# A change to a kernel

A Trainium2 kernel in raw Bass. Each change is traced through the code before it is run; then its result is given, and at the end why.

## The inputs

From the reference program:

~~~python
kernel_name = 'mk_sandwich_d2_jaxref_r8_a190e8'
~~~

The reference program's inputs, by name, type and shape:

~~~text
L0_attn_x: float32 [4, 1024, 128]
L0_attn_norm_w: float32 [128]
L0_attn_norm_b: float32 [128]
L0_attn_qkv_w: float32 [384, 128]
L0_attn_qkv_b: float32 [384]
L0_attn_proj_w: float32 [128, 128]
L0_attn_proj_b: float32 [128]
L0_ffn_w_up: float32 [512, 128]
L0_ffn_w_down: float32 [128, 512]
L1_attn_Wq: float32 [128, 128]
L1_attn_bq: float32 [128]
L1_attn_Wk: float32 [128, 128]
L1_attn_bk: float32 [128]
L1_attn_Wv: float32 [128, 128]
L1_attn_bv: float32 [128]
L1_attn_Wo: float32 [128, 128]
L1_attn_bo: float32 [128]
L1_ffn_Wg: float32 [128, 24]
L1_ffn_W1: float32 [24, 128, 512]
L1_ffn_b1: float32 [24, 512]
L1_ffn_W2: float32 [24, 512, 128]
L1_ffn_b2: float32 [24, 128]
L1_ffn_ln_hid_w: float32 [4, 512]
L1_ffn_ln_hid_b: float32 [4, 512]
L1_ffn_ln_out_w: float32 [128]
L1_ffn_ln_out_b: float32 [128]
~~~

## The kernel

This version passes the check below. Parts that the changes do not touch are left out, as marked.

~~~python
from contextlib import ExitStack
import numpy as np
import concourse.bass as bass
from concourse import mybir
F32 = mybir.dt.float32
BF16 = mybir.dt.bfloat16
I32 = mybir.dt.int32
ALU = mybir.AluOpType
ACT = mybir.ActivationFunctionType
AX = mybir.AxisListType
P = 128
B, L, D = 4, 1024, 128
T = B * L // P
TB = L // P
FF = 512
FC = FF // P
CH = 512
# ... lines 18 to 20 left out
HEADS, HD = 16, 8
NQ = HEADS // 4
class Chain:
    def __init__(self, engine, sem):
        self.engine, self.sem, self.n = engine, sem, 0
    def mark(self, op):
        op.then_inc(self.sem, 1)
        self.n += 1
        return op
    def wait(self):
        self.engine.wait_ge(self.sem, self.n)
    def run(self, op):
        self.mark(op)
        self.wait()
# ... lines 35 to 38 left out
def finish_stats(nc, chain, st, mean, vn, t1, t2, n=D):
# ... lines 40 to 45 left out
def clear_semaphores(pool, R):
    for s in R.pop("used", ()):
        pool.sem_clear(s)
# ... lines 49 to 52 left out
    for _ in range(3):
# ... lines 54 to 58 left out
        sb = lambda n, s, d=F32: ctx.enter_context(nc.sbuf_tensor(n, s, d))
        pb = lambda n: ctx.enter_context(nc.psum_tensor(n, [P, 512], F32))
        used = []
        sem = lambda n: used.append(ctx.enter_context(nc.semaphore(n))) or used[-1]
        X, ident, ones = R["X"], R["ident"], R["ones"]
# ... lines 64 to 69 left out
        rows = sb("a_rows", [1, 3, P])
        rows2 = sb("a_rows2", [1, 2, P])
        bvf = sb("a_bvf", [P, 1])
        st = sb("a_st", [P, T, 6])
# ... lines 74 to 85 left out
        pT = [pb("a_pt0"), pb("a_pt1")]
        pG, pR, pS, pM = pb("a_pg"), pb("a_pr"), pb("a_ps"), pb("a_pm")
# ... lines 88 to 96 left out
        r_mm, r_done, b_read = sem("r_mm"), sem("r_done"), sem("b_read")
        t1_mm, t1_done, s_mm, nm_done, exp_done, w_done = (sem(n) for n in (
            "t1_mm", "t1_done", "s_mm", "nm_done", "exp_done", "w_done"))
        m_mm, m_done, n_mm, n_done = sem("m_mm"), sem("m_done"), sem("n_mm"), sem("n_done")
        o_mm, o_read, abs_done, abs_mm = sem("o_mm"), sem("o_read"), sem("abs_done"), sem("abs_mm")
        r_ready, ln_done, nmr_done, y_done = sem("r_ready"), sem("ln_done"), sem("nmr_done"), sem("y_done")
        vs, ps = sem("a_vec"), sem("a_pool")
        block = ctx.enter_context(nc.Block())
        @block.sync
        def _(sp):
            for b in range(B):
                sp.dma_start(X[:, b * TB:(b + 1) * TB, :],
                             A["x"][b * L:(b + 1) * L, :].rearrange("(t p) d -> p t d", p=P)).then_inc(x_in[b], 16)
# ... lines 110 to 148 left out
        def _(pool):
            nc.gpsimd.memset(R["c_eps"], EPS).then_inc(ones_done, 1)
            nc.gpsimd.memset(R["c_eps2"], EPS * EPS).then_inc(ones_done, 1)
            nc.gpsimd.memset(R["c_ln_eps"], LN_EPS).then_inc(ones_done, 1)
            nc.gpsimd.memset(ones[:], 1.0).then_inc(ones_done, 1)
            nc.gpsimd.memset(Z[:, :, D:D + 1], 1.0).then_inc(ones_done, 1)
            nc.gpsimd.memset(ident[:], 0.0).then_inc(ps, 1)
            pool.wait_ge(ps, 1)
            nc.gpsimd.affine_select(out=ident[:], in_=ident[:], compare_op=ALU.not_equal, fill=1.0,
                                    base=0, pattern=[[-1, P]], channel_multiplier=1).then_inc(ident_done, 1)
            for b in range(B):
                pool.wait_ge(r_ready, b + 1)
                for t in range(b * TB, (b + 1) * TB):
                    y = nc.gpsimd.tensor_scalar(Y[:, t, :], X[:, t, :], mean[:, t:t + 1], r1[:, t:t + 1],
                                                ALU.subtract, ALU.mult)
                y.then_inc(ln_done, 1)
            for b in range(B - 1):
                tb = slice(b * TB, (b + 1) * TB)
                pool.wait_ge(y_done, b + 1)
                nc.gpsimd.tensor_tensor(X[:, tb, :], X[:, tb, :], Y[:, tb, :], ALU.add).then_inc(ps, 1)
            pool.wait_ge(ps, B)
# ... lines 170 to 367 left out
def feed_forward(nc, R, A):
    with ExitStack() as ctx:
        sb = lambda n, s, d=F32: ctx.enter_context(nc.sbuf_tensor(n, s, d))
        pb = lambda n: ctx.enter_context(nc.psum_tensor(n, [P, 512], F32))
        used = []
        sem = lambda n: used.append(ctx.enter_context(nc.semaphore(n))) or used[-1]
        X, ident, ones = R["X"], R["ident"], R["ones"]
        Z = sb("f_z", [P, T, D])
        ZT = sb("f_zt", [P, B * L])
        H = sb("f_h", [P, 2, FC, CH])
        SQ = sb("f_sq", [P, 3, FC, CH])
        O = sb("f_o", [P, T, D])
        st = sb("f_st", [P, T, 6])
        mean, v128, r1, r2, t1, t2, ssq, mean2, q1, q2, nmr = (sb(f"f_s{i}", [P, T]) for i in range(11))
        PARTS = (slice(0, 3 * TB), slice(3 * TB, T))
        pT = [pb("f_pt0"), pb("f_pt1")]
# ... lines 384 to 388 left out
        up_mm, h_done, sq_done, down_mm, o_read = (sem(n) for n in (
            "up_mm", "h_done", "sq_done", "down_mm", "o_read"))
# ... lines 391 to 393 left out
        vs, ps = sem("f_vec"), sem("f_pool")
        block = ctx.enter_context(nc.Block())
# ... lines 396 to 433 left out
        def _(pool):
            clear_semaphores(pool, R)
            for k in range(NCH):
                pool.wait_ge(sq_done, FC * (k + 1))
                nc.gpsimd.tensor_tensor(SQ[:, k % 3, 0:2, :], SQ[:, k % 3, 0:2, :], SQ[:, k % 3, 2:4, :], ALU.add
                                        ).then_inc(ps, 1)
                pool.wait_ge(ps, k + 1)
                nc.gpsimd.tensor_tensor(SQ[:, k % 3, 0, :], SQ[:, k % 3, 0, :], SQ[:, k % 3, 1, :], ALU.add
                                        ).then_inc(sqs_done, 1)
            pool.wait_ge(u2_done, 1)
            nc.gpsimd.tensor_tensor(X[:, 2 * TB:3 * TB, :], X[:, 2 * TB:3 * TB, :], Z[:, 2 * TB:3 * TB, :], ALU.add
                                    ).then_inc(ps, 1)
            for b in range(2):
                tb = slice(b * TB, (b + 1) * TB)
                pool.wait_ge(u_done, b + 1)
                nc.gpsimd.tensor_tensor(X[:, tb, :], X[:, tb, :], Z[:, tb, :], ALU.add).then_inc(ps, 1)
            pool.wait_ge(ps, NCH + 3)
# ... lines 451 to 527 left out
        def _(pe):
# ... lines 529 to 544 left out
            def down(k):
# ... lines 546 to 548 left out
                for j in range(4):
                    for f in range(FC):
                        last = mm(pD[k % 2][:, j * P:(j + 1) * P], H[:, k % 2, f, j * P:(j + 1) * P],
                                  R["down_t"][:, f * P:(f + 1) * P], start=f == 0, stop=f == FC - 1)
                last.then_inc(down_mm, 1)
            def sums(k):
# ... lines 555 to 557 left out
                for j in range(4):
                    last = mm(pQ[k % 2][:, j:j + 1], SQ[:, k % 3, 0, j * P:(j + 1) * P], ones[:, 0:1],
# ... lines 560 to 576 left out
SCALE = float(HD) ** -0.5
MAX_SHIFT = 20.0
SPLIT_Q = (0, 0, 0, 1, 1, 2)
SPLIT_K = (0, 1, 2, 0, 1, 0)
RUNS = ((0, 3), (3, 2), (5, 1))
ROW_SHIFT = 8 * len(SPLIT_Q)
ROWS_QK = ROW_SHIFT + 3
def load_queries(queue, S, Q, b, c, ts, sem):
    for a in range(2):
        src = S["q"][b, a, :, :, ts].rearrange("g (r n h) t -> (g r) n h t", n=NQ, h=2)[:, c, :, :]
        queue.dma_start(Q[64 * a:64 * a + ROW_SHIFT, :, :], src).then_inc(sem, 16)
def load_keys(queue, S, K, b, c, sem):
    for a in range(2):
        for g, count in RUNS:
            src = S["k"][b, a, 0:count, :, :].rearrange("s (r n h) t -> (s r) n h t", n=NQ, h=2)[:, c, :, :]
            queue.dma_start(K[64 * a + 8 * g:64 * a + 8 * (g + count), :, :], src).then_inc(sem, 16)
def load_shifts(queue, S, Q, b, c, ts, sem):
    for a in range(2):
        queue.dma_start(Q[64 * a + ROW_SHIFT:64 * a + ROWS_QK, :, :], S["sh"][b, :, 8 * a + 2 * c:8 * a + 2 * c + 2, ts]
                        ).then_inc(sem, 16)
DMAS_Q = 2
DMAS_K = 2 * len(RUNS)
UNITS = B * NQ
def second_projections(nc, R, A, S):
    with ExitStack() as ctx:
        sb = lambda n, s, d=F32: ctx.enter_context(nc.sbuf_tensor(n, s, d))
        pb = lambda n: ctx.enter_context(nc.psum_tensor(n, [P, 512], F32))
# ... lines 604 to 609 stand in the diff
        wv = sb("b_wv", [P, P])
        bab = sb("b_bab", [P, 4])
        bv = sb("b_bv", [P, P])
        cs = sb("b_cs", [P, 2, L])
# ... lines 614 to 626 stand in the diff
        pA = [pb("b_pa0"), pb("b_pa1")]
# ... lines 628 to 639 stand in the diff
        block = ctx.enter_context(nc.Block())
        @block.sync
        def _(sp):
            for dst, src in ((wab, "w_ab"), (wv, "wv1_t"), (bab, "b_ab"), (cs, "cos_sin"), (blk, "head_sum")):
                sp.dma_start(dst[:], A[src]).then_inc(w_in, 16)
            sp.dma_start(bv[:], A["bv1"].partition_broadcast(P)).then_inc(w_in, 16)
# ... lines 646 to 652 stand in the diff
                sp.wait_ge(mid_done, i + 1)
                for a in range(2):
                    rows = slice(64 * a, 64 * a + 64)
                    if w == 0:
                        for run, (g, count) in enumerate(RUNS):
                            sp.dma_start(S["q"][b, a, g:g + count, :, ts].rearrange("g p t -> p g t"),
                                         parts[rows, slot(i), run:run + 1, ts].broadcast_to([64, count, CH])
                                         ).then_inc(part_out[slot(i)], 16)
                    else:
                        sp.dma_start(S["k"][b, a, :, :, ts].rearrange("s p t -> p s t"), parts[rows, slot(i), :, ts]
# ... lines 663 to 677 stand in the diff
                tb = slice(b * TB, (b + 1) * TB)
                act.wait_ge(var_done, b + 1)
                nc.scalar.activation(r1[:, tb], v128[:, tb], ACT.Sqrt, bias=R["c_eps"],
                                     scale=1.0 / D).then_inc(std_done, 1)
            def zt(k):
# ... lines 683 to 690 stand in the diff
                nc.scalar.copy(N2[:, w, k * CH:(k + 1) * CH], pN[32 * w:32 * w + HEADS, :]).then_inc(n_read, 1)
            def mid(i):
                act.wait_ge(r_done, i + 1)
                nc.scalar.copy(part(i, 1), r[:, i % 2, :]).then_inc(mid_done, 1)
# ... lines 695 to 721 left out
        def _(pool):
            clear_semaphores(pool, R)
            nc.gpsimd.memset(pad[:], 0.0).then_inc(pad_done, 1)
            def last_part(i):
                pool.wait_ge(mid_done, i + 1)
                nc.gpsimd.tensor_tensor(part(i, 2), r[:, i % 2, :], part(i, 1),
                                        ALU.subtract).then_inc(lo_done, 1)
            for i in range(2 * NCH):
                pool.wait_ge(ab_read, 2 * i + 2)
                if i >= 2:
                    pool.wait_ge(sq_done, i - 1)
                    pool.wait_ge(r_done, i - 1)
                nc.gpsimd.tensor_tensor(q[:, i % 2, :], ta[:, i % 2, :], tb_[:, i % 2, :], ALU.add).then_inc(q_done, 1)
                if i >= 2:
                    last_part(i - 2)
            last_part(2 * NCH - 2)
            last_part(2 * NCH - 1)
        @block.vector
        def _(v):
# ... lines 741 to 755 left out
            def rotate(i):
# ... lines 757 to 763 left out
                nc.vector.scalar_tensor_tensor(tb_[:, i % 2, :], pB[i % 2][:], bab[:, 2 * w + 1:2 * w + 2],
                                               cs[:, 1, t0:t0 + CH], ALU.add, ALU.mult).then_inc(ab_read, 1)
            def value(k):
                v.wait_ge(v_mm, k + 1)
                nc.vector.tensor_tensor(
# ... lines 769 to 771 left out
                    ALU.add).then_inc(v_read, 1)
            def remainder(i):
                v.wait_ge(hi_done, i + 1)
                if i >= 2:
                    v.wait_ge(mid_done, i - 1)
                    v.wait_ge(lo_done, i - 1)
                nc.vector.tensor_tensor(r[:, i % 2, :], q[:, i % 2, :], part(i, 0),
                                        ALU.subtract).then_inc(r_done, 1)
# ... lines 780 to 793 stand in the diff
            rotate(0)
            value(0)
            for i in range(2 * NCH):
# ... lines 797 to 803 left out
                remainder(i)
                if i % 4 == 1 and b < B:
# ... lines 806 to 818 stand in the diff
        def _(pe):
            mm = nc.tensor.matmul
# ... lines 821 to 827 left out
            def norms(i):
                q0 = 32 * (i % 2)
                if i >= 2:
                    pe.wait_ge(n_read, i - 1)
                pe.wait_ge(sq_done, i + 1)
# ... lines 833 to 835 left out
            for k in range(NCH):
                pe.wait_ge(zt_done, k + 1)
                for w in range(2):
# ... lines 839 to 844 left out
                    if w == 0:
                        if k >= 1:
                            pe.wait_ge(v_read, k)
                        for j in range(4):
                            last = mm(pV[:, j * P:(j + 1) * P], ZT[:, (4 * k + j) * P:(4 * k + j + 1) * P], wv[:],
                                      start=True, stop=True)
                        last.then_inc(v_mm, 1)
# ... lines 852 to 856 left out
            norms(2 * NCH - 1)
            pe.wait_ge(n_read, 2 * NCH)
# ... lines 859 to 938 stand in the diff
NX = 4
TH = TB // 2
LATE = ((6, 0, 0), (8, 1, 0), (22, 2, 1), (25, 3, 1))
RING = 3
# ... lines 943 to 951 left out
BUFFER = {slot: n % RING for n, slot in enumerate(SLOTS)}
GR = 4
GT = T // GR
NE = 24
CAP = -(-2 * GT * P // NE)
ROWS = 96
EB = 4
NB = NE // EB
TPB = 3
NT = NB * TPB
NXS = 4
FLIGHT = 4
EARLY = 6
# ... lines 965 to 978 left out
def gather(nc, R, k, dst, rows, idx, op=ALU.bypass):
    if k >= FLIGHT:
        landed(nc.gpsimd, R, k - FLIGHT)
    nc.gpsimd.indirect_dma_start(dst, None, rows, bass.IndirectOffsetOnAxis(ap=idx, axis=0),
                                 compute_op=op).then_inc(R["landed"][k % FLIGHT], 16)
# ... lines 984 to 988 left out
class Room:
    def __init__(self, *parts):
        self.parts, self.used = parts, [0] * len(parts)
    def take(self, *shape, dtype=F32):
        n = int(np.prod(shape))
        words = n if dtype in (F32, I32) else n // 2
        k = next(i for i, ap in enumerate(self.parts) if self.used[i] + words <= ap.shape[-1])
        flat = self.parts[k][:, self.used[k]:self.used[k] + words]
        self.used[k] += words
        if dtype != F32:
            flat = flat.bitcast(dtype)
        names = "abcd"[:len(shape)]
        return flat.rearrange("p (" + " ".join(names) + ") -> p " + " ".join(names), **dict(zip(names, shape)))
class Routes:
    def __init__(self, room, buffers):
        self.HOT = [room.take(2 * GT, ROWS) for _ in range(buffers)]
        self.PAY = [room.take(2 * GT, 3, NE) for _ in range(buffers)]
        self.LP = room.take(2 * GT, 2, NE)
        self.M = room.take(2 * GT, 2, NE, dtype=BF16)
        self.PF = room.take(2, GT + 1, 2 * NE, dtype=BF16)
        self.p2, self.valid, self.sl, self.row, self.low, self.base, self.g = (room.take(2 * GT, 2) for _ in range(7))
        self.zs, self.gs = room.take(2 * GT), room.take(2 * GT)
        self.VAL = room.take(2 * GT, 2, 3)
        self.tok_i, self.tok = room.take(2 * GT, dtype=I32), room.take(2 * GT)
        self.pos_i, self.pos = room.take(ROWS, dtype=I32), room.take(ROWS)
        self.MAP = room.take(3, NB, EB)[0:ROWS]
        self.Mt = self.M.rearrange("p (h i) k e -> p h i (k e)", h=2)
# ... lines 1016 to 1028 left out
    def __init__(self, nc, v, c, R, W, pair):
        self.nc, self.v, self.c, self.R, self.W, self.pair = nc, v, c, R, W, pair
        flat = lambda ap: ap.rearrange("p h b r k -> p (h b r) k")[:, 2 * GT * pair:2 * GT * (pair + 1)]
        self.EX, self.eidx, self.quarter, self.take = (flat(R["EX"]), flat(R["eidx"]), flat(R["quarter"]),
                                                       R["take"][:, 2 * GT * pair:2 * GT * (pair + 1), :])
# ... lines 1034 to 1097 left out
        nc, R, MAP = self.nc, self.R, self.W.MAP
# ... lines 1099 to 1107 left out
        nc, R = self.nc, self.R
# ... lines 1109 to 1118 left out
    last = mm(o[:, NE:2 * NE], R["onesb"], W.PF[:, h % 2, GT, 0:NE], start=False, stop=True)
# ... lines 1120 to 1124 left out
        last = nc.tensor.matmul(bank[0:ROWS, 0:3 * NE], W.HOT[h % n][:, m, :], W.PAY[h % n][:, m, :, :].rearrange("p q e -> p (q e)"),
                                start=m == 0, stop=m == 2 * GT - 1)
# ... lines 1127 to 1131 left out
        last = nc.tensor.matmul(bank[ROWS:P, j * 3 * NB:(j + 1) * 3 * NB], R["ident"][0:ROWS, 32 * j:32 * j + 32],
                                W.MAP[:, :, :, EB - 1], start=True, stop=True)
    last.then_inc(R["last_mm"], 1)
def late_products(nc, pe, R, OT, k, i, bank):
# ... lines 1136 to 1139 left out
    for j in range(TH):
        if i % 2 == 0:
            last = nc.tensor.transpose(bank[:, j * P:(j + 1) * P], (R["O"], None, R["SO"])[i][:, j, :], R["ident"][:])
        if i == 1:
            last = nc.tensor.matmul(bank[:, j * P:(j + 1) * P], OT[:, j * P:(j + 1) * P], R["wo"][:], start=True, stop=True)
        if i == 3:
            last = nc.tensor.matmul(bank[:, j * NE:(j + 1) * NE], OT[:, j * P:(j + 1) * P], R["wg"][:], start=True, stop=True)
    last.then_inc(R["late_mm"], 1)
class LateChain:
    def __init__(self, nc, v, c, R, OT, banks):
        self.nc, self.v, self.c, self.R, self.OT, self.banks = nc, v, c, R, OT, banks
        self.st, self.top, self.ix, self.low, self.LG = (R[n] for n in ("l_st", "l_top", "l_ix", "l_low", "l_lg"))
        self.mean, self.v128, self.r1, self.t1, self.t2 = R["l_small"]
    def read(self, p, i):
        nc, R = self.nc, self.R
# ... lines 1155 to 1177 left out
    def output_normed(self):
        SO = self.R["SO"]
# ... lines 1180 to 1184 left out
        x = self.R["X"][:, self.tiles(p), :]
# ... lines 1186 to 1192 left out
    def choices(self, p):
        nc, c, R = self.nc, self.c, self.R
# ... lines 1195 to 1209 left out
        last = nc.vector.tensor_copy(R["quarter"][:, hs, b, :, :], grouped(self.low[:]))
        if b < B - 1:
            c.run(last)
        else:
            last.then_inc(R["ex_ready"], 1)
            self.v.wait_ge(R["ex_ready"], p // B + 1)
def second_scores(nc, R, A, S):
# ... lines 1217 to 1224 stand in the diff
        rec = sb("s_rec", [P, 4, 4])
        OT = sb("s_ot", [P, CH])
        wsum = sb("s_wsum", [P, NE])
        iota_i = sb("s_iota", [P, NE], I32)
        O, W1, W2 = R["O"], R["W1"], R["W2"]
        room = Room(W2[:, EARLY:NE].rearrange("p e c d -> p (e c d)"))
        W = Routes(room, 2)
        bf, bd = room.take(FF + D), room.take(FF + D)
        bsum = room.take(1)
        pS = [ctx.enter_context(nc.psum_tensor(f"s_ps{i}", [P, 2 * CH], F32)) for i in range(RING)]
        acc = [ctx.enter_context(nc.psum_tensor(f"s_acc{i}", [P, CH], F32)) for i in range(2)]
# ... lines 1236 to 1247 stand in the diff
        def over_halves(engine, half):
            half(0, True)
            with engine.Fori(1, UNROLLED) as k:
                half(k, False)
            for k in range(UNROLLED, HB):
# ... lines 1253 to 1278 stand in the diff
                    token_rows(sp, R, n // NQ - 1)
            sp.wait_ge(split_done, 6)
            sp.wait_ge(R["rows_done"], 2)
# ... lines 1282 to 1292 stand in the diff
                        act.wait_ge(scores, k * (2 * G) + (2 * g + pair + 1))
                        if pair == 0 and (g >= 4 or not first):
                            act.wait_ge(av_done, k * G + (g - 3))
                        nc.scalar.activation(E[g % 4][:, 2 * pair:2 * pair + 2, :],
                                             pS[BUFFER["score", 2 * g + pair]][:].rearrange("p (a s) -> p a s", a=2),
                                             ACT.Exp, scale=SCALE).then_inc(exp_done, 1)
            half(0, True)
            with act.Fori(1, UNROLLED) as k:
                half(k, False)
            exponents(nc, act, R, 0)
            with act.Fori(UNROLLED, HB) as k:
                half(k, False)
        @block.gpsimd
        def _(pool):
# ... lines 1307 to 1314 left out
            pool.wait_ge(c_done, 2)
            nc.gpsimd.tensor_copy(R["iota"], iota_i[:]).then_inc(c_done, 1)
# ... lines 1317 to 1322 stand in the diff
                nc.gpsimd.affine_select(out=I3[:], in_=I3[:], compare_op=ALU.not_equal, fill=1.0, base=-32 * q,
                                        pattern=[[-1, NE]], channel_multiplier=1).then_inc(one_done, 1)
# ... lines 1325 to 1327 left out
            nc.gpsimd.tensor_tensor(bd, bf, BS[:], ALU.subtract).then_inc(split_done, 1)
# ... lines 1329 to 1332 left out
            nc.gpsimd.tensor_tensor(bd[64:P, :], bd[64:P, :], BS[64:P, :], ALU.subtract).then_inc(split_done, 1)
# ... lines 1334 to 1344 left out
        @block.vector
        def _(v):
# ... lines 1347 to 1352 stand in the diff
                nc.vector.tensor_copy(V4[n % 2][:, :, :, 0:HD],
                                      R["V"][:, n // NQ % B * NQ + n % NQ, :, :].rearrange("p t (h e) -> p t h e", h=4)
# ... lines 1355 to 1426 left out
        def _(pe):
# ... lines 1428 to 1440 left out
                if what == "late":
                    pe.wait_ge(R["late_read"], k * NX + (i + 1 - NX))
# ... lines 1443 to 1450 stand in the diff
                    rows = slice(64 * a, 64 * a + ROWS_QK)
                    last = nc.tensor.matmul(pS[BUFFER["score", 2 * g + pair]][:, a * CH:(a + 1) * CH],
                                            K[c % 2][rows, pair, j * P:(j + 1) * P],
                                            Q[c % 2][rows, pair, :], start=True, stop=True)
                last.then_inc(scores, 1)
            def av(k, first, g):
                c, hu, j = g // TB, g // TB, g % TB
                if j == 0:
                    pe.wait_ge(v_staged, k * NQ + (c + 1))
# ... lines 1460 to 1462 left out
                for h in range(4):
                    last = nc.tensor.matmul(acc[hu % 2][32 * h:32 * h + 32, :], V4[c % 2][:, j, h, :],
                                            E[g % 4][:, h, :], start=j == 0, stop=j == TB - 1)
                last.then_inc(av_done, 1)
            def transposes(k, first, hu):
                pe.wait_ge(acc_read, k * HU + (hu + 1))
                for t in range(4):
                    last = nc.tensor.transpose(output_bank(hu % HU)[:, t * P:(t + 1) * P],
# ... lines 1471 to 1501 left out
            def half(k, first):
                unrolled = isinstance(k, int) and k >= UNROLLED
                for g in range(G):
# ... lines 1505 to 1514 left out
                    for step, i, halves in LATE:
                        if g == step and not first:
                            pe.wait_ge(o_done, k * HU + halves)
                            buffer_free(k, first, ("late", i))
# ... lines 1519 to 1524 stand in the diff
            transposes(HB - 1, False, HU - 1)
def token_rows(sp, R, p):
# ... lines 1527 to 1530 left out
    sp.dma_start(R["x_rows"][t:t + TH].rearrange("t p d -> p t d"), R["X"][:, t:t + TH, :]).then_inc(R["x_saved"], 16)
def expert_layers(nc, R, A, DR):
    with ExitStack() as ctx:
        sb = lambda n, s, d=F32: ctx.enter_context(nc.sbuf_tensor(n, s, d))
        pb = lambda n: ctx.enter_context(nc.psum_tensor(n, [P, 512], F32))
        sem = lambda n: ctx.enter_context(nc.semaphore(n))
# ... lines 1537 to 1546 stand in the diff
        GA = quarters[0:NGA]
        places = [q.rearrange("p (t d) -> p t d", d=D) for q in quarters]
        base = lambda h, half, i: places[(0 if h == GR - 1 else NGA) + 2 * i + half]
        YN, XO = (lambda h, half: base(h, half, 0)), (lambda h, half: base(h, half, 1))
        spare = X[:].rearrange("p t d -> p (t d)")
# ... lines 1552 to 1554 left out
        OT = space.take(CH)
# ... lines 1556 to 1573 left out
        vs = sem("e_vec")
        block = ctx.enter_context(nc.Block())
# ... lines 1576 to 1582 left out
        def _(sp):
# ... lines 1584 to 2029 left out
def build(nc, A, out):
    with ExitStack() as ctx:
        sb = lambda n, s, d=F32: ctx.enter_context(nc.sbuf_tensor(n, s, d))
        consts = sb("consts", [P, 8])
        R = {
            "X": sb("x_res", [P, T, D]), "ident": sb("ident", [P, P]), "ones": sb("ones", [P, P]),
            "c_eps": consts[:, 0:1], "c_eps2": consts[:, 1:2], "c_ln_eps": consts[:, 2:3],
        }
        with nc.sbuf_tensor("up_t", [P, FF], F32) as R["up_t"], nc.sbuf_tensor("down_t", [P, FF], F32) as R["down_t"]:
            first_attention(nc, R, A)
            feed_forward(nc, R, A)
        flag = sb("flag", [1, 8], I32)
        R["flag"] = flag[0:1, 0:1]
        R["V"] = sb("v_all", [P, UNITS, TB, 32])
# ... lines 2044 to 2051 stand in the diff
        R["landed"] = [ctx.enter_context(nc.semaphore(f"landed{i}")) for i in range(FLIGHT)]
        R["W1"], R["W2"] = sb("w_1", [P, NE, FF]), sb("w_2", [P, NE, FC, D])
        R["x_tokens"] = [nc.dram_tensor(f"x_tokens{i}", (T // 2, P, D), F32, kind="Internal").ap() for i in range(2)]
# ... lines 2055 to 2060 left out
        R["take"], R["lnh"] = sb("take", [P, T, 2], I32), sb("ln_hid", [P, 2, GR, FC])
# ... lines 2062 to 2069 left out
        DR = {"out": out,
              "h": [nc.dram_tensor(f"h_rows{h}", (NT, P, FF), F32, kind="Internal").ap() for h in range(GR)],
              "y": [nc.dram_tensor(f"y_rows{h}", (NE, ROWS, D), F32, kind="Internal").ap() for h in range(GR)]}
        second_scores(nc, R, A, S)
        expert_layers(nc, R, A, DR)
def layout(inputs):
# ... lines 2076 to 2078 left out
    got = {
# ... lines 2080 to 2088 left out
    a2, dim, n, pair = np.meshgrid(range(2), range(8), range(4), range(2), indexing="ij")
    head = (4 * n + 2 * pair + a2).ravel()
# ... lines 2091 to 2094 left out
    got["w_ab"] = f(np.stack([a["L1_attn_" + w][r].T for w, _, r in order], axis=1))
    got["b_ab"] = f(np.stack([a["L1_attn_" + c][r] for _, c, r in order], axis=1))
    inv = (np.float32(1) / np.power(np.float32(10000), np.arange(0, HD, 2, dtype=np.float32) / np.float32(HD)))
    angle = np.outer(np.arange(L, dtype=np.float32), inv).astype(np.float32)
# ... lines 2099 to 2105 stand in the diff
    got["bo"] = f(a["L1_attn_bo"])
    got["w_gate"] = f(a["L1_ffn_Wg"])
    got["w1"] = f(a["L1_ffn_W1"])
    got["w2"] = f(a["L1_ffn_W2"])
# ... lines 2110 to 2116 left out
def kernel(**inputs):
# ... lines 2118 to 2121 left out
    A = {k: nc.dram_tensor(f"in_{k}", z.shape, mybir.dt.from_np(z.dtype), kind="ExternalInput").ap()
# ... lines 2123 to 2127 left out
~~~

## The check

Each version is built for the chip and then run in the instruction-level simulator with its race detector on. The run must end, and the outputs must be finite and agree with the reference within bounds. A version can fail by a data race, a semaphore race, a deadlock, NaN or inf, wrong values, a read of memory that it has not written, or a refusal by the build. The simulator fills memory that was never written with NaN and refuses most reads of bytes that still belong to an earlier tile. The race detector takes semaphore waits and drains, with what follows from them, as order. Queue order serves between TensorE's matmuls and transposes, except in the row-tile case below; on another engine it does not order a compute instruction's write after an earlier compute instruction's read, whatever the distance. It also counts as data races, when nothing orders them, two engines on one PSUM bank and 32-partition quadrant, reads included; two matmuls from different row tiles of one tiling mode into one bank and quadrant; and two Pool instructions in which different Q7 cores both read or both write the same 16 partitions, the cores being counted from each operand's start partition. A wait on an engine's compute instruction covers its earlier compute instructions. Most reads of SBUF or PSUM bytes last written under another tensor's name are refused, padding included.

## Change 1, to the kernel above

~~~diff
--- before.py
+++ after.py
@@ -604,6 +604,8 @@
         used = []
         sem = lambda n: used.append(ctx.enter_context(nc.semaphore(n))) or used[-1]
         X, ident = R["X"], R["ident"]
+        parts = sb("b_parts", [P, 4, 3, L], BF16)
+        sh, pad = sb("b_sh", [HEADS, B, L], BF16), sb("b_pad", [HEADS, L], BF16)
         Z = sb("b_z", [P, T, D])
         ZT = sb("b_zt", [P, B * L])
         wab = sb("b_wab", [P, 4, P])
@@ -614,13 +616,9 @@
         blk = sb("b_blk", [P, HEADS], BF16)
         ta, tb_, q, r = (sb(f"b_{n}", [P, 2, CH]) for n in ("ta", "tb", "q", "r"))
         sq = sb("b_sq", [P, 2, CH], BF16)
-        parts = sb("b_parts", [P, 4, 3, L], BF16)
         N2 = sb("b_n2", [HEADS, 2, B * L])
-        m2 = sb("b_m2", [HEADS, L])
-        sh = sb("b_sh", [HEADS, B, L], BF16)
-        kmax, mmax = sb("b_kmax", [HEADS, B]), sb("b_mmax", [HEADS, B])
+        top = sb("b_top", [HEADS, 2, B])
         ok = sb("b_ok", [HEADS, 2])
-        pad = sb("b_pad", [HEADS, L], BF16)
         st = sb("b_st", [P, T, 6])
         mean, v128, r1, t1, t2 = (sb(f"b_s{i}", [P, T]) for i in range(5))
         pT = [pb("b_pt0"), pb("b_pt1")]
@@ -628,12 +626,12 @@
         pB = [pb("b_pb0"), pb("b_pb1")]
         pN, pV = pb("b_pn"), pb("b_pv")
         (w_in, var_done, std_done, z_done, zt_mm, zt_done, ab_mm, ab_read, q_done, hi_done, r_done, mid_done,
-         lo_done, sq_done, n_mm, n_read, v_mm, v_read, m2_done, sh_done, m_done, pad_done, sh_out,
+         lo_done, sq_done, n_mm, n_read, v_mm, v_read, kmax_done, sh_done, pad_done,
          ok_done, ok_mm) = (sem("b_" + n) for n in (
              "w_in", "var_done", "std_done", "z_done", "zt_mm", "zt_done", "ab_mm", "ab_read", "q_done", "hi_done",
-             "r_done", "mid_done", "lo_done", "sq_done", "n_mm", "n_read", "v_mm", "v_read", "m2_done", "sh_done",
-             "m_done", "pad_done", "sh_out", "ok_done", "ok_mm"))
-        part_out = [sem(f"b_part_out{i}") for i in range(4)]
+             "r_done", "mid_done", "lo_done", "sq_done", "n_mm", "n_read", "v_mm", "v_read", "kmax_done", "sh_done",
+             "pad_done", "ok_done", "ok_mm"))
+        part_out, shift_out, pad_out = R["part_out"], R["shift_out"], R["pad_out"]
         vs = sem("b_vec")
         slot = lambda i: 2 * (i // 4 % 2) + i % 2
         part = lambda i, n: parts[:, slot(i), n, (i // 2 % 2) * CH:(i // 2 % 2 + 1) * CH]
@@ -646,7 +644,16 @@
             sp.wait_ge(pad_done, 1)
             for b in range(B):
                 for s in range(1, 3):
-                    sp.dma_start(S["sh"][b, s], pad[:]).then_inc(sh_out, 16)
+                    sp.dma_start(S["sh"][b, s], pad[:]).then_inc(pad_out, 16)
+            for i in range(2):
+                for a in range(2):
+                    sp.dma_start(R["K"][i][64 * a + ROW_SHIFT:64 * a + ROWS_QK, :, :],
+                                 A["minus_ones"].rearrange("s (h t) -> s h t", h=2)).then_inc(R["ones_in"], 16)
+            def first_unit(c):
+                for i in range(2):
+                    sp.wait_ge(part_out[i], 2 * 16 * (6, 2)[i])
+                load_queries(sp, S, R["Q"][c], 0, c, slice(0, CH), R["qk_in"][c])
+                load_keys(sp, S, R["K"][c], 0, c, R["qk_in"][c])
             def parts_row(i):
                 b, w, ts = i // 4, i % 2, slice(i // 2 % 2 * CH, (i // 2 % 2 + 1) * CH)
                 sp.wait_ge(lo_done, i + 1)
@@ -663,15 +670,14 @@
                                      ).then_inc(part_out[slot(i)], 16)
             def shift_row(b):
                 sp.wait_ge(sh_done, b + 1)
-                sp.dma_start(S["sh"][b, 0], sh[:, b, :]).then_inc(sh_out, 16)
+                sp.dma_start(S["sh"][b, 0], sh[:, b, :]).then_inc(shift_out[b], 16)
             for i in range(2 * NCH):
                 parts_row(i)
                 if i % 4 == 3 and i >= 7:
                     shift_row(i // 4 - 1)
+                if i in (8, 10):
+                    first_unit(i // 2 - 4)
             shift_row(B - 1)
-            sp.wait_ge(sh_out, B * 3 * 16)
-            for i in range(4):
-                sp.wait_ge(part_out[i], B // 2 * 2 * 16 * (6, 2)[i % 2])
         @block.scalar
         def _(act):
             def std(b):
@@ -683,8 +689,9 @@
                 act.wait_ge(zt_mm, k + 1)
                 nc.scalar.copy(ZT[:, k * CH:(k + 1) * CH], pT[k % 2][:]).then_inc(zt_done, 1)
             def shift(b):
-                act.wait_ge(m2_done, b + 1)
-                nc.scalar.activation(m2[:], m2[:], ACT.Sqrt).then_inc(m_done, 1)
+                act.wait_ge(kmax_done, b + 1)
+                nc.scalar.activation(sh[:, b, :], N2[:, 0, b * L:(b + 1) * L], ACT.Sqrt,
+                                     scale=top[:, 1, b:b + 1]).then_inc(sh_done, 1)
             def norms(i):
                 k, w = i // 2, i % 2
                 act.wait_ge(n_mm, i + 1)
@@ -780,14 +787,8 @@
             def bounds(b):
                 tb = slice(b * L, (b + 1) * L)
                 v.wait_ge(n_read, 4 * b + 4)
-                c.run(nc.vector.tensor_reduce(kmax[:, b:b + 1], N2[:, 1, tb], AX.X, ALU.max))
-                if b >= 1:
-                    v.wait_ge(sh_done, b)
-                nc.vector.tensor_scalar(m2[:], N2[:, 0, tb], kmax[:, b:b + 1], None, ALU.mult).then_inc(m2_done, 1)
-            def shifts(b):
-                v.wait_ge(m_done, b + 1)
-                c.mark(nc.vector.tensor_reduce(mmax[:, b:b + 1], m2[:], AX.X, ALU.max))
-                nc.vector.tensor_scalar(sh[:, b, :], m2[:], -1.0, None, ALU.mult).then_inc(sh_done, 1)
+                nc.vector.tensor_reduce(top[:, 1, b:b + 1], N2[:, 1, tb], AX.X, ALU.max).then_inc(kmax_done, 1)
+                c.mark(nc.vector.tensor_reduce(top[:, 0, b:b + 1], N2[:, 0, tb], AX.X, ALU.max))
             stats(0)
             normed(0)
             v.wait_ge(w_in, 6 * 16)
@@ -806,13 +807,12 @@
                     normed(b)
                 if i % 4 == 2 and i >= 6:
                     bounds(i // 4 - 1)
-                if i % 4 == 3 and i >= 7:
-                    shifts(i // 4 - 1)
             bounds(B - 1)
-            shifts(B - 1)
+            v.wait_ge(kmax_done, B)
             c.wait()
-            c.run(nc.vector.tensor_reduce(ok[:, 0:1], mmax[:], AX.X, ALU.max))
-            nc.vector.tensor_scalar(ok[:, 1:2], ok[:, 0:1], MAX_SHIFT / SCALE, None, ALU.is_le).then_inc(ok_done, 1)
+            c.run(nc.vector.tensor_tensor(top[:, 0, :], top[:, 0, :], top[:, 1, :], ALU.mult))
+            c.run(nc.vector.tensor_reduce(ok[:, 0:1], top[:, 0, :], AX.X, ALU.max))
+            nc.vector.tensor_scalar(ok[:, 1:2], ok[:, 0:1], (MAX_SHIFT / SCALE) ** 2, None, ALU.is_le).then_inc(ok_done, 1)
             v.wait_ge(ok_mm, 1)
             c.run(nc.vector.tensor_scalar(R["flag"], pN[0:1, 0:1], HEADS - 0.5, None, ALU.is_lt))
         @block.tensor
@@ -859,80 +859,85 @@
             pe.wait_ge(ok_done, 1)
             mm(pN[0:1, 0:1], ok[:, 1:2], R["ones"][0:HEADS, 0:1], start=True, stop=True).then_inc(ok_mm, 1)
         R["used"] = used
-def exact_maxima(nc, R, S):
-    with ExitStack() as ctx:
-        sb = lambda n, s, d=F32: ctx.enter_context(nc.sbuf_tensor(n, s, d))
-        sem = lambda n: ctx.enter_context(nc.semaphore(n))
-        Q, K = sb("m_q", [P, 2, L], BF16), sb("m_k", [P, 2, L], BF16)
-        mt = sb("m_mt", [P, TB, 4])
-        neg, rest = sb("m_neg", [4, L]), sb("m_rest", [4, L])
-        parts = sb("m_parts", [4, 3, L], BF16)
-        pS = [ctx.enter_context(nc.psum_tensor(f"m_ps{i}", [P, 1024], F32)) for i in range(2)]
-        pT = ctx.enter_context(nc.psum_tensor("m_pt", [P, 1024], F32))
-        qk_in, s_mm, max_done, t_mm, parts_done, shift_out, vs = (sem("m_" + n) for n in (
-            "qk_in", "s_mm", "max_done", "t_mm", "parts_done", "shift_out", "vec"))
-        block = ctx.enter_context(nc.Block())
-        NS = TB * 4
-        @block.gpsimd
-        def _(pool):
-            clear_semaphores(pool, R)
-        @block.sync
-        def _(sp):
-            slow = sp.value_load(R["flag"], min_val=0, max_val=1)
-            with sp.If(slow > 0):
-                for u in range(UNITS):
-                    b, n = u // NQ, u % NQ
-                    load_queries(sp, S, Q, b, n, slice(0, L), qk_in)
-                    load_keys(sp, S, K, b, n, qk_in)
-                    sp.wait_ge(parts_done, u + 1)
-                    for h in range(4):
-                        head = 8 * (h % 2) + 2 * n + h // 2
-                        sp.dma_start(S["sh"][b, :, head:head + 1, :].rearrange("s o t -> o s t"), parts[h:h + 1, :, :]
-                                     ).then_inc(shift_out, 16)
-                    sp.wait_ge(shift_out, 64 * (u + 1))
-        @block.vector
-        def _(v):
-            slow = v.value_load(R["flag"], min_val=0, max_val=1)
-            with v.If(slow > 0):
-                with v.Fori(0, UNITS) as n:
-                    for i in range(NS):
-                        v.wait_ge(s_mm, n * NS + (i + 1))
-                        nc.vector.tensor_reduce(mt[:, i // 4, i % 4:i % 4 + 1], pS[i % 2][:], AX.X,
-                                                ALU.max, negate=True).then_inc(max_done, 1)
-                    v.wait_ge(t_mm, n + 1)
-                    nc.vector.tensor_copy(neg[:], pT[0:4, :]).then_inc(vs, 1)
-                    v.wait_ge(vs, n * 5 + 1)
-                    nc.vector.tensor_copy(parts[:, 0, :], neg[:]).then_inc(vs, 1)
-                    v.wait_ge(vs, n * 5 + 2)
-                    nc.vector.tensor_tensor(rest[:], neg[:], parts[:, 0, :], ALU.subtract).then_inc(vs, 1)
-                    v.wait_ge(vs, n * 5 + 3)
-                    nc.vector.tensor_copy(parts[:, 1, :], rest[:]).then_inc(vs, 1)
-                    v.wait_ge(vs, n * 5 + 4)
-                    nc.vector.tensor_tensor(rest[:], rest[:], parts[:, 1, :], ALU.subtract).then_inc(vs, 1)
-                    v.wait_ge(vs, n * 5 + 5)
-                    nc.vector.tensor_copy(parts[:, 2, :], rest[:]).then_inc(parts_done, 1)
-                    v.wait_ge(parts_done, n + 1)
-        @block.tensor
-        def _(pe):
-            slow = pe.value_load(R["flag"], min_val=0, max_val=1)
-            with pe.If(slow > 0):
-                with pe.Fori(0, UNITS) as n:
-                    pe.wait_ge(qk_in, n * (16 * (DMAS_Q + DMAS_K)) + 16 * (DMAS_Q + DMAS_K))
-                    for i in range(NS):
-                        st, h = i // 4, i % 4
-                        pair, a = h // 2, h % 2
-                        rows = slice(64 * a, 64 * a + ROW_SHIFT)
-                        if i >= 2:
-                            pe.wait_ge(max_done, n * NS + (i - 1))
-                        for half in range(2):
-                            last = nc.tensor.matmul(pS[i % 2][:, half * CH:(half + 1) * CH],
-                                                    Q[rows, pair, st * P:(st + 1) * P],
-                                                    K[rows, pair, half * CH:(half + 1) * CH], start=True, stop=True)
-                        last.then_inc(s_mm, 1)
-                    pe.wait_ge(max_done, n * NS + NS)
-                    for st in range(TB):
-                        last = nc.tensor.transpose(pT[0:4, st * P:(st + 1) * P], mt[:, st, :], R["ident"][:])
-                    last.then_inc(t_mm, 1)
+class ExactMaxima:
+    def __init__(self, nc, R, S, room, banks, sem, again):
+        self.nc, self.R, self.S, self.again = nc, R, S, again
+        self.NS = TB * 4
+        self.Q, self.K = room.take(2, L, dtype=BF16), room.take(2, L, dtype=BF16)
+        self.mt = room.take(TB, 4)
+        self.top, self.rest = room.take(L)[0:4], room.take(L)[0:4]
+        self.parts = room.take(3, L, dtype=BF16)[0:4]
+        self.pS, self.pT = banks[0:2], banks[2]
+        self.qk_in, self.s_mm, self.max_done, self.t_mm, self.parts_done, self.shift_out, self.vs = (
+            sem("m_" + n) for n in ("qk_in", "s_mm", "max_done", "t_mm", "parts_done", "shift_out", "vec"))
+    def sync(self, sp):
+        nc, R, S = self.nc, self.R, self.S
+        slow = sp.value_load(R["flag"], min_val=0, max_val=1)
+        with sp.If(slow > 0):
+            for i in range(4):
+                sp.wait_ge(R["part_out"][i], B // 2 * 2 * 16 * (6, 2)[i % 2])
+            for b in range(B):
+                sp.wait_ge(R["shift_out"][b], 16)
+            for u in range(UNITS):
+                b, n = u // NQ, u % NQ
+                load_queries(sp, S, self.Q, b, n, slice(0, L), self.qk_in)
+                load_keys(sp, S, self.K, b, n, self.qk_in)
+                sp.wait_ge(self.parts_done, u + 1)
+                for h in range(4):
+                    head = 8 * (h % 2) + 2 * n + h // 2
+                    sp.dma_start(S["sh"][b, :, head:head + 1, :].rearrange("s o t -> o s t"), self.parts[h:h + 1, :, :]
+                                 ).then_inc(self.shift_out, 16)
+                sp.wait_ge(self.shift_out, 64 * (u + 1))
+            for c in range(2):
+                sp.wait_ge(R["qk_in"][c], 16 * (DMAS_Q + DMAS_K + 2))
+                load_shifts(sp, S, R["Q"][c], 0, c, slice(0, CH), self.again)
+    def vector(self, v):
+        nc, R, NS = self.nc, self.R, self.NS
+        mt, top, rest, parts, vs = self.mt, self.top, self.rest, self.parts, self.vs
+        slow = v.value_load(R["flag"], min_val=0, max_val=1)
+        with v.If(slow > 0):
+            with v.Fori(0, UNITS) as n:
+                for i in range(NS):
+                    v.wait_ge(self.s_mm, n * NS + (i + 1))
+                    nc.vector.tensor_reduce(mt[:, i // 4, i % 4:i % 4 + 1], self.pS[i % 2][:], AX.X,
+                                            ALU.max).then_inc(self.max_done, 1)
+                v.wait_ge(self.t_mm, n + 1)
+                nc.vector.tensor_copy(top, self.pT[0:4, :]).then_inc(vs, 1)
+                v.wait_ge(vs, n * 5 + 1)
+                nc.vector.tensor_copy(parts[:, 0, :], top).then_inc(vs, 1)
+                v.wait_ge(vs, n * 5 + 2)
+                nc.vector.tensor_tensor(rest, top, parts[:, 0, :], ALU.subtract).then_inc(vs, 1)
+                v.wait_ge(vs, n * 5 + 3)
+                nc.vector.tensor_copy(parts[:, 1, :], rest).then_inc(vs, 1)
+                v.wait_ge(vs, n * 5 + 4)
+                nc.vector.tensor_tensor(rest, rest, parts[:, 1, :], ALU.subtract).then_inc(vs, 1)
+                v.wait_ge(vs, n * 5 + 5)
+                nc.vector.tensor_copy(parts[:, 2, :], rest).then_inc(self.parts_done, 1)
+                v.wait_ge(self.parts_done, n + 1)
+    def tensor(self, pe):
+        nc, R, NS = self.nc, self.R, self.NS
+        Q, K, pS = self.Q, self.K, self.pS
+        slow = pe.value_load(R["flag"], min_val=0, max_val=1)
+        with pe.If(slow > 0):
+            with pe.Fori(0, UNITS) as n:
+                pe.wait_ge(self.qk_in, n * (16 * (DMAS_Q + DMAS_K)) + 16 * (DMAS_Q + DMAS_K))
+                for i in range(NS):
+                    st, h = i // 4, i % 4
+                    pair, a = h // 2, h % 2
+                    rows = slice(64 * a, 64 * a + ROW_SHIFT)
+                    if i >= 2:
+                        pe.wait_ge(self.max_done, n * NS + (i - 1))
+                    for half in range(2):
+                        last = nc.tensor.matmul(pS[i % 2][:, half * CH:(half + 1) * CH],
+                                                Q[rows, pair, st * P:(st + 1) * P],
+                                                K[rows, pair, half * CH:(half + 1) * CH], start=True, stop=True)
+                    last.then_inc(self.s_mm, 1)
+                pe.wait_ge(self.max_done, n * NS + NS)
+                for st in range(TB):
+                    last = nc.tensor.transpose(self.pT[0:4, st * P:(st + 1) * P], self.mt[:, st, :], R["ident"][:])
+                last.then_inc(self.t_mm, 1)
+            pe.wait_ge(self.parts_done, UNITS)
+            pe.wait_ge(self.again, 2 * 2 * 16)
 HB = 2 * B
 HU = NQ
 G = HU * TB
@@ -1217,8 +1222,7 @@
     with ExitStack() as ctx:
         sb = lambda n, s, d=F32: ctx.enter_context(nc.sbuf_tensor(n, s, d))
         sem = lambda n: ctx.enter_context(nc.semaphore(n))
-        Q = [sb(f"s_q{i}", [P, 2, CH], BF16) for i in range(2)]
-        K = [sb(f"s_k{i}", [P, 2, L], BF16) for i in range(2)]
+        Q, K, qk_in = R["Q"], R["K"], R["qk_in"]
         V4 = [sb(f"s_v{i}", [P, TB, 4, 32]) for i in range(2)]
         E = [sb(f"s_e{i}", [P, 4, CH]) for i in range(4)]
         AS = [sb(f"s_as{i}", [P, CH]) for i in range(2)]
@@ -1236,12 +1240,12 @@
         output_bank = lambda hu: pS[BUFFER["output", hu]][:, 0:CH]
         route_bank = lambda hu: pS[BUFFER["output", hu]][:, CH:2 * CH]
         late_bank = lambda i: pS[BUFFER["late", i]][:, 0:CH]
-        qk_in = [sem(f"qk_in{i}") for i in range(2)]
         scores, exp_done, av_done, v_staged, acc_read, tr_mm, o_done, rec_done = (sem("s_" + n) for n in (
             "scores", "exp_done", "av_done", "v_staged", "acc_read", "tr_mm", "o_done", "rec_done"))
         v_zero, c_done, w_in, b_in, b_done, one_done, split_done = (sem("s_" + n) for n in (
             "v_zero", "c_done", "w_in", "b_in", "b_done", "one_done", "split_done"))
-        vs, ones_in = sem("s_vec"), sem("s_ones_in")
+        vs, again = sem("s_vec"), sem("s_again")
+        exact = ExactMaxima(nc, R, S, Room(*(e[:].rearrange("p a s -> p (a s)") for e in E)), pS, sem, again)
         block = ctx.enter_context(nc.Block())
         UNROLLED = 5
         LOAD = 16 * (DMAS_Q + DMAS_K + 2)
@@ -1253,26 +1257,37 @@
                 half(k, False)
         @block.sync
         def _(sp):
+            def stored(b):
+                for i in range(2):
+                    sp.wait_ge(R["part_out"][2 * (b % 2) + i], (b // 2 + 1) * 2 * 16 * (6, 2)[i])
+                sp.wait_ge(R["shift_out"][b], 16)
             def load(k, c):
                 half, b = k // B, k % B
                 ts = slice(half * CH, (half + 1) * CH)
-                load_queries(sp, S, Q[c % 2], b, c, ts, qk_in[c % 2])
+                if half == 0 and c == 0:
+                    stored(b)
+                if k or c >= 2:
+                    load_queries(sp, S, Q[c % 2], b, c, ts, qk_in[c % 2])
                 load_shifts(sp, S, Q[c % 2], b, c, ts, qk_in[c % 2])
-                if k or c:
+                if k or c >= 2:
                     load_keys(sp, S, K[c % 2], b, c, qk_in[c % 2])
             def w2(es):
                 sp.dma_start(W2[:, es].rearrange("p e c d -> p (e c) d"),
                              A["w2"][es].rearrange("e (c p) d -> p (e c) d", p=P)).then_inc(R["w2_in"], 16)
+            sp.wait_ge(R["pad_out"], B * 2 * 16)
             for n in range(HB * NQ):
                 if n >= 2:
                     sp.wait_ge(scores, 2 * TB * (n - 1))
                 load(n // NQ, n % NQ)
                 if n == 1:
+                    exact.sync(sp)
                     sp.dma_start(R["wo"][:], A["wo_t"]).then_inc(w_in, 16)
                     sp.dma_start(R["bo"][:], A["bo"].partition_broadcast(P)).then_inc(w_in, 16)
                     sp.dma_start(R["wg"][:], A["w_gate"]).then_inc(w_in, 16)
                     sp.dma_start(bf, A["b12"]).then_inc(b_in, 16)
                     sp.dma_start(R["lnh"][:], A["ln_hid"]).then_inc(R["ln_in"], 16)
+                    for b in range(1, B):
+                        stored(b)
                     sp.dma_start(W1[:], A["w1"].rearrange("e d f -> d e f")).then_inc(R["w_in"], 16)
                     w2(slice(0, EARLY))
                 if n % NQ == NQ - 1 and n >= 2 * NQ - 1:
@@ -1282,11 +1297,6 @@
             w2(slice(EARLY, NE))
         @block.scalar
         def _(act):
-            load_keys(act, S, K[0], 0, 0, qk_in[0])
-            for i in range(2):
-                for a in range(2):
-                    act.dma_start(K[i][64 * a + ROW_SHIFT:64 * a + ROWS_QK, :, :],
-                                  A["ones_row"].rearrange("s (h t) -> s h t", h=2)).then_inc(ones_in, 16)
             def half(k, first):
                 for g in range(G):
                     for pair in range(2):
@@ -1317,6 +1327,7 @@
             nc.gpsimd.affine_select(out=R["before"], in_=R["onesb"], compare_op=ALU.is_gt, fill=0.0,
                                     base=0, pattern=[[1, P]], channel_multiplier=-1).then_inc(c_done, 1)
             token_numbers(nc, pool, R, W, 0)
+            clear_semaphores(pool, R)
             nc.gpsimd.memset(I3[:], 0.0).then_inc(one_done, 1)
             for q in range(3):
                 pool.wait_ge(one_done, q + 1)
@@ -1347,6 +1358,7 @@
             c = Chain(v, vs)
             chain = LateChain(nc, v, c, R, OT[:], [late_bank(i) for i in range(NX)])
             choice = Choice(nc, v, c, R, W, 0)
+            exact.vector(v)
             v.wait_ge(v_zero, 4)
             v.wait_ge(c_done, 4)
             def stage(n):
@@ -1443,8 +1455,8 @@
             def score(k, first, g, pair):
                 c, j = g // TB, g % TB
                 if j == 0 and pair == 0:
-                    if first and c < 2:
-                        pe.wait_ge(ones_in, 16 * 4)
+                    if first and c == 0:
+                        pe.wait_ge(R["ones_in"], 16 * 4)
                     pe.wait_ge(qk_in[c % 2], k * (2 * LOAD) + LOAD * (c // 2 + 1))
                 buffer_free(k, first, ("score", 2 * g + pair))
                 for a in range(2):
@@ -1519,6 +1531,7 @@
                             late_products(nc, pe, R, OT, k, i, late_bank(i))
                     if first and g == G - 1:
                         pe.wait_ge(w_in, 48)
+            exact.tensor(pe)
             over_halves(pe, half)
             av(HB - 1, False, G - 2)
             av(HB - 1, False, G - 1)
@@ -1537,10 +1550,11 @@
         X, ident, W1, W2 = R["X"], R["ident"], R["W1"], R["W2"]
         IDX, G128, G96, take, BS, I3, lnh = R["IDX"], R["G128"], R["G96"], R["take"], R["BS"], R["I3"], R["lnh"]
         XS = R["XS"]
-        XT = [sb(f"e_xt{i}", [P, TPB * P]) for i in range(2)]
+        kept = Room(R["qk"][:])
+        XT = [kept.take(TPB * P) for i in range(2)]
+        HT = [kept.take(TPB * P) for c in range(FC)]
+        YS = [kept.take(EB, D)[0:ROWS], sb("e_ys1", [ROWS, EB, D])]
         HS = sb("e_hs", [P, NT, FF])
-        HT = [sb(f"e_ht{c}", [P, TPB * P]) for c in range(FC)]
-        YS = [sb(f"e_ys{i}", [ROWS, EB, D]) for i in range(2)]
         YA = sb("e_ya", [P, GT, 2, D])
         values = R["V"][:].rearrange("p n t e -> p (n t e)")
         quarters = [values[:, i * FF:(i + 1) * FF] for i in range(B * TB * D // FF)]
@@ -2044,8 +2058,14 @@
         S = {n: nc.dram_tensor(f"parts_{n}", (B, 2, count, P // 2, L), BF16, kind="Internal").ap()
              for n, count in (("q", len(SPLIT_Q)), ("k", 3))}
         S["sh"] = nc.dram_tensor("shifts", (B, 3, HEADS, L), BF16, kind="Internal").ap()
+        R["qk"] = sb("qk", [P, 3 * L])
+        kept = Room(R["qk"][:])
+        R["K"], R["Q"] = ([kept.take(2, n, dtype=BF16) for i in range(2)] for n in (L, CH))
+        for n in ("ones_in", "pad_out"):
+            R[n] = ctx.enter_context(nc.semaphore("b_" + n))
+        for n, count in (("qk_in", 2), ("part_out", 4), ("shift_out", B)):
+            R[n] = [ctx.enter_context(nc.semaphore(f"b_{n}{i}")) for i in range(count)]
         second_projections(nc, R, A, S)
-        exact_maxima(nc, R, S)
         R["w_in"] = ctx.enter_context(nc.semaphore("experts_in"))
         for n in SIGNALS:
             R[n] = ctx.enter_context(nc.semaphore("x_" + n))
@@ -2099,7 +2119,7 @@
     sign = np.where(dim < 4, -1, 1).astype(np.float32)[:, None]
     got["cos_sin"] = f(np.stack([np.cos(angle)[:, dim % 4].T, sign * np.sin(angle)[:, dim % 4].T], axis=1))
     got["head_sum"] = ((8 * a2 + 2 * n + pair).reshape(P, 1) == np.arange(HEADS)).astype(mybir.dt.np(BF16))
-    got["ones_row"] = np.ones((3, 2 * L), mybir.dt.np(BF16))
+    got["minus_ones"] = np.full((3, 2 * L), -1, mybir.dt.np(BF16))
     got["wv1_t"] = f(a["L1_attn_Wv"].T)
     got["bv1"] = f(a["L1_attn_bv"])
     got["wo_t"] = f(a["L1_attn_Wo"].T)
~~~

### Trace

1. The diff, hunk by hunk.
   - `second_projections`: `parts`, `sh`, `pad` are allocated first. `m2`, `kmax`, `mmax` go and `top` [16,2,4] comes. `m2_done`, `m_done`, `sh_out` go and `kmax_done` comes. `part_out`, `shift_out`, `pad_out` come from R.
   - Its sync queue: pads go on `pad_out`, minus ones into `R["K"]` rows 48..50 of each half, `first_unit(c)` loads, shifts on `shift_out[b]`, and the closing waits are removed.
   - Its scalar queue: `shift` writes `sh[:, b, :]` as Sqrt(N2 * top). Its vector queue: `bounds` without `shifts`, and a new flag test.
   - `exact_maxima` becomes class `ExactMaxima`, using rooms in `E` and the banks `pS`.
   - `second_scores`: Q, K, qk_in from R; `again`; `stored`; `load` skips some loads; `exact.*` calls; `clear_semaphores` moves into its pool queue.
   - `expert_layers`: XT, HT, YS[0] from `R["qk"]`. `build`: `qk` and the semaphores. `layout`: `minus_ones`.

2. Room sizes in `R["qk"]` [P, 3072] words. K takes 2 × (2·1024/2 = 1024) = 2048 and Q takes 2 × 512 = 1024, total 3072. It fits exactly. In the experts, XT takes 2·384 = 768, HT takes 4·384 = 1536 and YS[0] takes 512, total 2816. It fits.

3. ExactMaxima room: four parts of 4·512 = 2048 words. Q 1024 and K 1024 fill E0. `mt` takes 32 in E1, `top` 1024 more, used 1056. `rest` needs 1024: 2080 > 2048, so E2. `parts` takes 3·1024/2 = 1536: E1 1056+1536 does not fit and E2 1024+1536 does not fit, so E3. It fits. `take(L)` gives [P, 1024] and `[0:4]` is [4, 1024]. `parts` is [4,3,1024], and `parts[h:h+1, :, :]` is legal.

4. Banks: `pS` has RING = 3 tensors of [P, 1024]. `banks[0:2]` and `banks[2]` match the old shapes. `pT[0:4, st*P...]` stays within two banks.

5. First-phase sync program. `first_unit(0)` comes after `parts_row(8)`, waiting `part_out[0] >= 192` and `part_out[1] >= 64`. Slot(i) = 2*(i//4%2)+i%2. For b = 0, slot 0 gets i=0,2 with 6 DMAs each, 12·16 = 192. Slot 1 gets 2 each, 4·16 = 64. However `parts_row(8)` has slot 2*(2%2)+0 = 0 and is issued before `first_unit(0)`, so it increments `part_out[0]` too. Can the wait at 192 be met by increments of row 8? The left-out lines around `mid_done`/`hi_done` show nothing on the sync side. Row 8 reuses slot 0, so an earlier wait on `part_out[0]` must guard the overwrite of `parts`: the writers of part(8, ·) must wait until `part_out[0]` reaches 192. `parts_row(8)` waits `lo_done >= 9` and `mid_done >= 9`, which follow those writes.

6. The writer of part(8,0), the activity signalled by `hi_done`, must have such a guard for the passing code to be free of a race on `parts`; its line is left out. With it, 192 is reached before row 8's DMAs start, and the wait is satisfied by ordered increments. For slot 1, row 9 is not yet issued at i = 8, so `part_out[1] >= 64` is exact. At i = 10, rows 9 (slot 1) and 10 (slot 0) are issued behind the same order.

7. `first_unit` loads Q[c] with DMAS_Q = 2 and K[c] with 6, on `qk_in[c]`. In the scores, `load(0,c)` for c<2 issues only `load_shifts` (2). Total 10 = DMAS_Q+DMAS_K+2, and LOAD = 160. Counts agree. Does `load_keys` for batch 0 read both halves of `S["k"]`? Rows i=1 and i=3, both slot 1, are covered by 64. Queries use ts 0..512 from i=0. All are waited for.

8. Rows of K: keys fill 64a..64a+48 and minus ones 48..51. Q rows 48..51 are shifts. The score is q·k − shift, as `minus_ones` flips the sign. Before, shift = −m2 against ones. The sign is consistent: `sh` is +sqrt. In the exact branch `negate=True` is dropped, also consistent. `"ones_row"` has no remaining reader in the printed lines.

9. Sqrt: scale = `top[:,1,b]`, N2·kmax, written to bf16 `sh`. The old value was rounded to bf16 after sqrt·−1, the same. `N2[:, 0, ...]` is written by the scalar queue (`n_read`). Does `shift(b)` wait for it? `kmax_done >= b+1` comes from a vector instruction after `n_read >= 4b+4`, so the completion of those copies is covered. The scale operand is [16,1] fp32 in SBUF, legal for ScalarE.

10. Where is `shift(b)` called by act? Those lines are left out but unchanged. The old chain was v bounds at i%4==2, act shift, v shifts at i%4==3. `bounds` no longer waits for act, so dependence only shrinks. `sh_done` was incremented by vector, now by act; sync waits only.

11. Vector tail: `v.wait_ge(kmax_done, B)`, then `c.wait()` covers the `mmax`-like marks on `top[:,0,:]`. `top[:,0]*top[:,1]` in place, run; reduce to `ok[:,0:1]`. WAR: does act's read of `top[:,1]` conflict? The tail does not write `top[:,1]`. Test: maxq²·maxk² ≤ (MAX_SHIFT/SCALE)²; N2 holds squared norms and the old m2 was sqrt of the product. Consistent. `top[:, 1, b]` writes are disjoint per b.

12. Flag: v's `c.run(... R["flag"])` waits on completion, and Block end follows. In `second_scores` the engines load it after the block. The old `exact_maxima` did likewise.

13. Removed end waits: the store DMAs of phase 1 that may still run past the block read `parts`, `sh`, `pad`. Their SBUF is then reused by the tensors of `second_scores`. The first-phase tensors are `parts` (4·3·1024·2 = 24576 bytes), `sh` 8192, `pad` 2048, total 34816 bytes at the lowest addresses after R's. What lands there? Between, R allocates `W1` (24·512·4 = 49152 bytes) and `W2` (49152 bytes) right after `second_projections`. `W1` comes first: only semaphores are printed between `second_projections` and it. So `parts`, `sh`, `pad` lie under `W1`. The first write of W1 is `sp.dma_start(W1[:]...)`, after `stored(1..3)` at n == 1.

14. `stored(b)`: for b = 2, `part_out[0] >= 2·192 = 384`, `part_out[1] >= 128`; for b = 3, slots 2 and 3 likewise. `shift_out[b]` for b 0..3 (0 in `load(0,0)`). `pad_out >= B*2*16 = 128` is waited at the start. All reads of the 34816 bytes end before W1 is written. The order of the allocations closes it.

15. Can `stored(1)`, waiting `part_out[2] >= 192`, be met by batch 3's increments (i=12)? Batch 3's rows were started only behind the reuse guard of the slot, as in step 6. `stored(0)` waits 192 on slot 0 likewise.

16. Semaphore clear: `clear_semaphores(pool, R)` clears phase 1's `used` in `second_scores`' pool after `token_numbers`. `used` holds only `sem(...)` entries; R's are outside. But the `with ExitStack` of phase 1 releases those ids, and new semaphores of `second_scores` may receive them. Formerly the clear was in `exact_maxima`, whose own semaphores were allocated after release too, so names would collide there as well unless ids are not reused at once. `feed_forward` clears `first_attention`'s in the same way, first in pool, while its other engines run. This suggests release does not hand them out at once, or a left-out rule applies; the shown lines leave it open. In the new placement, `second_scores` has more semaphores than `exact_maxima` had, plus R's SIGNALS, and the former code's `second_scores` may have taken ids cleared there. With FIFO ids, the cleared ones would only be reached after the rest is used up. The number: `a` and `f` sets were cleared earlier, so free ids exist.

17. Exact branch when the flag is 0: `exact.sync` is skipped, `again` unused. pe's program order `exact.tensor(pe)` then scores; sync places `exact.sync` after load(0,0), load(0,1). With flag 1, `sp` waits `qk_in[c] >= 160`, reloads the shifts, and pe waits `again >= 64`. E was used by exact's Q/K; act writes E only after `scores`, after pe's waits. Vector's value_load precedes the V4 staging. The pool's W2-room use does not overlap E.
    `qk_in` after exact stays 160, as the reload uses `again`. On the slow path `sp` waits `scores` only from n = 2, after exact, so no cycle.

18. Reads of Q by pe: the first wait `qk_in[c] >= 160` covers all 10 DMAs. `ones_in` is waited at c == 0 first, 64 = 4 DMAs, covering both K. K minus-one rows and key rows are disjoint.
    Rows `load_shifts` reads: S["sh"][b, 0..2]; 0 by `shift_out`, 1..2 by `pad_out`. Covered.

19. Names: the experts write XT, HT, YS over bytes of K and Q under one tensor, `qk`. The writes follow the block end; every Q/K load has been waited for by pe. HT and XT are written before they are read, and dtype changes are under the same tensor. YS[0] as `[0:ROWS]` matches its [96,4,128] shape.

20. Space: `qk` adds 12288 bytes to R for all later phases. In `second_scores`, s_q (2·2048) and s_k (2·4096) leave, 12288, net zero. In the experts, XT 3072, HT 6144, YS0 2048 leave, 11264, net +1024. In phase 1, +12288 less `m2` 4096; ZT, Z, N2 are the large ones: Z 16384, ZT 16384, N2 32768, parts 24576, cs 8192, ta..r 16384, sh 8192, about 130 KiB, plus X 16384 and V (16·8·32·4 = 16384), about 175 KiB. Under 208.
    Experts: X 16384, V 16384, W1 and W2 98304, HS 12·512·4 = 24576, YA 4·2·128·4 = 4096, qk 12288, YS1 2048, total 174080 before the left-out ones; +1024 cannot be summed to the limit.

21. Forecast: the printed lines close the data paths. The riskiest new access is the `W1` load over bytes that phase 1's store DMAs still read, closed by `sp.wait_ge(R["pad_out"], ...)` and `stored(b)`. Remaining doubt lies in the moved clear and the left-out guard on `part_out`. A pass is expected.

Verdict before the run: it passes the check (chance of passing: 66 in 100).

### Result

The version passed the check. It also gave the right result on a Trainium2 chip.

## Why change 1 passed

A near version failed with a data race:

~~~text
RaceCondition: Single-core race (core 0)
WRITE(s_v0) without proper synchronization with prior op READ(b_sh) that updates b_shift_out0 to 16, but this WRITE only waited on b_shift_out0 >= 0. The prior op is SDMA packets on HWDGE queue of SP (qSPDynamicHW) engines 0,1,2,3,4,5,6,7,8,9,10,11,12,13,14,15 (#54 on engine 0).
Prior Instruction I-1706 :  SP DMACopy wait:S[b_sh_done]>=1 out=[dt.bfloat16@shifts_set:[[1024, 16], [1, 1024]]] in=[dt.bfloat16@b_sh_set:[[4096, 16], [1, 1024]]] queue=qSPDynamicHW mode=Copy oob_is_err=True cce_op=AluOpType.bypass single_packet=False ant_dge_precooked=True  update:S[b_shift_out0]+=16
[cut]
~~~

From that version to this one:

~~~diff
--- before.py
+++ after.py
@@ -605,4 +605,6 @@
         sem = lambda n: used.append(ctx.enter_context(nc.semaphore(n))) or used[-1]
         X, ident = R["X"], R["ident"]
+        parts = sb("b_parts", [P, 4, 3, L], BF16)
+        sh, pad = sb("b_sh", [HEADS, B, L], BF16), sb("b_pad", [HEADS, L], BF16)
         Z = sb("b_z", [P, T, D])
         ZT = sb("b_zt", [P, B * L])
@@ -615,10 +617,7 @@
         ta, tb_, q, r = (sb(f"b_{n}", [P, 2, CH]) for n in ("ta", "tb", "q", "r"))
         sq = sb("b_sq", [P, 2, CH], BF16)
-        parts = sb("b_parts", [P, 4, 3, L], BF16)
         N2 = sb("b_n2", [HEADS, 2, B * L])
-        sh = sb("b_sh", [HEADS, B, L], BF16)
         top = sb("b_top", [HEADS, 2, B])
         ok = sb("b_ok", [HEADS, 2])
-        pad = sb("b_pad", [HEADS, L], BF16)
         st = sb("b_st", [P, T, 6])
         mean, v128, r1, t1, t2 = (sb(f"b_s{i}", [P, T]) for i in range(5))
@@ -1288,4 +1287,6 @@
                     sp.dma_start(bf, A["b12"]).then_inc(b_in, 16)
                     sp.dma_start(R["lnh"][:], A["ln_hid"]).then_inc(R["ln_in"], 16)
+                    for b in range(1, B):
+                        stored(b)
                     sp.dma_start(W1[:], A["w1"].rearrange("e d f -> d e f")).then_inc(R["w_in"], 16)
                     w2(slice(0, EARLY))
~~~

The riskiest place is the removal of phase 1's closing waits: store DMAs may still read `b_parts`, `b_sh` and `b_pad` after the block ends and their SBUF is handed on. In the passing version these three are allocated first in the phase: 24576 + 8192 + 2048 = 34816 bytes. `R["W1"]` takes 49152 bytes from the same place, so all three lie under it. Its only printed early write is `sp.dma_start(W1[:], ...)`. Ahead of it on that queue stand `sp.wait_ge(R["pad_out"], B * 2 * 16)`, `stored(0)` in `load`, and `for b in range(1, B): stored(b)`.

In the near version `sh` came after `Z`, `ZT`, `parts` and `N2`, about 119856 bytes in, beyond the 98304 bytes of W1 and W2. The message names the pair: WRITE(s_v0) against READ(b_sh), the SP DMA that updates `b_shift_out0`, on which the write had waited only for >= 0. No printed wait on `shift_out` stands on the queues that fill `V4`. Hunks 1 and 2 move the bytes under W1, and hunk 3 guards that load.

The rule that decides, from the message and the Trainium skill's DMA page, is that an engine that overwrites a DMA's source must be ordered after that DMA's completion, as by a wait on its completion semaphore.

The trace in hindsight. Steps 13 and 14 decided it: the placement under W1 and the waits before its load. Step 20 is false in two terms. "HS 12·512·4 = 24576" should use NT = NB * TPB = 6 · 3 = 18, giving 36864. "YA 4·2·128·4 = 4096" should use GT = 32 / 4 = 8, giving 8192. The listed total is then 190464, not 174080; the pass settles that it fits. Step 10 is false where it says that `bounds` no longer waits for act: `bounds` still waits on `n_read`, which the scalar queue increments, and the wait on act that went is the one on `m_done` in `shifts`. Steps 5, 6 and 15 rested on the left-out reuse guard of `parts`, step 10 also on left-out calls, and step 16 on a guess about semaphore ids. The pass settles these doubts for the checker. Whether any run took the slow path under `R["flag"]` is not printed.

To carry over. When a phase's closing DMA waits are removed, work out in bytes which later tensor covers each buffer those DMAs still read, and find the completion wait before that tensor's first write.
